# Pacing the Pool queue's x-row and node-info gathers with small memsets into a new scratch tile

A Trainium2 kernel in raw Bass, reviewed for correctness before it was run.

## The reference

~~~python
import numpy as np
import jax
import jax.numpy as jnp
def _softmax(x, axis=-1):
    return jax.nn.softmax(x, axis=axis)
def _gelu(x):
    return jax.nn.gelu(x, approximate=True)
def _silu(x):
    return jax.nn.silu(x)
def _sigmoid(x):
    return jax.nn.sigmoid(x)
def _layernorm(x, axis=-1, eps=1e-05):
    m = jnp.mean(x, axis=axis, keepdims=True)
    v = jnp.var(x, axis=axis, keepdims=True)
    return (x - m) / jnp.sqrt(v + eps)
def _scatter_add(tgt, idx, src, axis=0):
    return tgt.at[idx].add(src)
def _segment_sum(src, seg, n):
    return jax.ops.segment_sum(src, seg, n)
kernel_name = 'mk_gnn_preln_d4_gnn_r64_111ab1'
def setup_inputs(seed: int=0):
    np.random.seed(seed)
    _w = jnp.asarray
    def _rec_inputs():
        import jax
        import jax.numpy as jnp
        _gk = jax.random.key(seed)
        x = -0.000202 + 1 * jax.random.normal(jax.random.fold_in(_gk, 1), (100000, 64), jnp.float32)
        src = jax.random.randint(jax.random.fold_in(_gk, 2), (50000,), 0, 100000, jnp.int32)
        dst = jax.random.randint(jax.random.fold_in(_gk, 3), (50000,), 0, 100000, jnp.int32)
        _o = jnp.argsort(dst, stable=True)
        src = src[_o]
        dst = dst[_o]
        edge_type_16 = jax.random.randint(jax.random.fold_in(_gk, 13), (50000,), 0, 16, jnp.int32)
        return (x, src, dst, edge_type_16)
    x, src, dst, edge_type_16 = _rec_inputs()
    def _L0_gnn_setup():
        import jax, jax.numpy as jnp
        import numpy as np
        N_NODES = 100000
        N_EDGES = 15625
        D_IN = 64
        D_OUT = 64
        N_RELS = 16
        key = jax.random.key(seed)
        k1, k2, k3, k4, k5 = jax.random.split(key, 5)
        feat = jax.random.normal(k1, (N_NODES, D_IN), dtype=jnp.float32)
        weight = jax.random.normal(k2, (N_RELS, D_IN, D_OUT), dtype=jnp.float32) * 0.05
        src = jax.random.randint(k3, (N_EDGES,), 0, N_NODES)
        dst = jax.random.randint(k4, (N_EDGES,), 0, N_NODES)
        etypes = jax.random.randint(k5, (N_EDGES,), 0, N_RELS)
        return {'feat': feat, 'weight': weight, 'src': src, 'dst': dst, 'etypes': etypes}
    _L0_gnn_all = _L0_gnn_setup()
    _L0_gnn_in = {k: v for k, v in _L0_gnn_all.items() if k in ('weight',)}
    del _L0_gnn_all
    def _L1_gnn_setup():
        import jax, jax.numpy as jnp
        import numpy as np
        N_NODES = 100000
        N_EDGES = 25000
        D = 64
        N_LAYERS = 3
        def _sage_conv(x, src, dst, Wl, Wr, b, n_nodes):
            msgs = x[src]
            summed = jax.ops.segment_sum(msgs, dst, num_segments=n_nodes)
            cnt = jax.ops.segment_sum(jnp.ones(src.shape[0], x.dtype), dst, num_segments=n_nodes)
            agg = summed / jnp.maximum(cnt, 1.0)[:, None]
            return agg @ Wl + x @ Wr + b
        key = jax.random.key(seed)
        k1, k2, k3, k4 = jax.random.split(key, 4)
        x = jax.random.normal(k1, (N_NODES, D), dtype=jnp.float32)
        edge_index = jax.random.randint(k2, (2, N_EDGES), 0, N_NODES, dtype=jnp.int64)
        scale = 1.0 / np.sqrt(D)
        Wl = jax.random.normal(k3, (N_LAYERS, D, D), dtype=jnp.float32) * scale
        Wr = jax.random.normal(k4, (N_LAYERS, D, D), dtype=jnp.float32) * scale
        b = jnp.zeros((N_LAYERS, D), dtype=jnp.float32)
        return {'x': x, 'edge_index': edge_index, 'Wl': Wl, 'Wr': Wr, 'b': b}
    _L1_gnn_all = _L1_gnn_setup()
    _L1_gnn_in = {k: v for k, v in _L1_gnn_all.items() if k in ('Wl', 'Wr', 'b')}
    del _L1_gnn_all
    def _L2_gnn_setup():
        import jax, jax.numpy as jnp
        import numpy as np
        N_NODES = 100000
        N_EDGES = 25000
        D_IN = 64
        D_OUT = 64
        key = jax.random.key(seed)
        k1, k2, k3, k4, k5 = jax.random.split(key, 5)
        feat = jax.random.normal(k1, (N_NODES, D_IN), dtype=jnp.float32)
        weight1 = jax.random.normal(k2, (D_IN, D_OUT), dtype=jnp.float32) * (1.0 / np.sqrt(D_IN))
        weight2 = jax.random.normal(k3, (D_IN, D_OUT), dtype=jnp.float32) * (1.0 / np.sqrt(D_IN))
        src = jax.random.randint(k4, (N_EDGES,), 0, N_NODES, dtype=jnp.int32)
        dst = jax.random.randint(k5, (N_EDGES,), 0, N_NODES, dtype=jnp.int32)
        return {'feat': feat, 'weight1': weight1, 'weight2': weight2, 'src': src, 'dst': dst}
    _L2_gnn_all = _L2_gnn_setup()
    _L2_gnn_in = {k: v for k, v in _L2_gnn_all.items() if k in ('weight1', 'weight2')}
    del _L2_gnn_all
    def _L3_gnn_setup():
        import jax, jax.numpy as jnp
        import numpy as np
        N, E_RAND, F_IN = (50000, 12500, 64)
        H1, C1 = (4, 32)
        H2, C2 = (1, 64)
        NEG_SLOPE = 0.2
        def gatv2(x, edge_index, Wl, bl, Wr, br, att, bias, H, C, concat):
            n = x.shape[0]
            src, dst = (edge_index[0], edge_index[1])
            xl = (x @ Wl.T + bl).reshape(n, H, C)
            xr = (x @ Wr.T + br).reshape(n, H, C)
            s = jax.nn.leaky_relu(xl[src] + xr[dst], NEG_SLOPE)
            e = jnp.einsum('ehc,hc->eh', s, att)
            m = jax.ops.segment_max(e, dst, num_segments=n)
            p = jnp.exp(e - m[dst])
            z = jax.ops.segment_sum(p, dst, num_segments=n)
            alpha = p / (z[dst] + 1e-16)
            out = jax.ops.segment_sum(xl[src] * alpha[:, :, None], dst, num_segments=n)
            out = out.reshape(n, H * C) if concat else out.mean(axis=1)
            return out + bias
        key = jax.random.key(seed)
        ks = jax.random.split(key, 16)
        er = jax.random.randint(ks[0], (2, E_RAND), 0, N)
        sl = jnp.tile(jnp.arange(N, dtype=er.dtype)[None, :], (2, 1))
        edge_index = jnp.concatenate([er, sl], axis=1)
        x = jax.random.normal(ks[1], (N, F_IN), dtype=jnp.float32)
        def lin(k, fan_out, fan_in):
            s = 1.0 / np.sqrt(fan_in)
            return jax.random.normal(k, (fan_out, fan_in), dtype=jnp.float32) * s
        inp = {'x': x, 'edge_index': edge_index, 'Wl1': lin(ks[2], H1 * C1, F_IN), 'bl1': jnp.zeros((H1 * C1,), jnp.float32), 'Wr1': lin(ks[3], H1 * C1, F_IN), 'br1': jnp.zeros((H1 * C1,), jnp.float32), 'att1': jax.random.normal(ks[4], (H1, C1), dtype=jnp.float32) * (1.0 / np.sqrt(C1)), 'bias1': jnp.zeros((H1 * C1,), jnp.float32), 'Wl2': lin(ks[5], H2 * C2, H1 * C1), 'bl2': jnp.zeros((H2 * C2,), jnp.float32), 'Wr2': lin(ks[6], H2 * C2, H1 * C1), 'br2': jnp.zeros((H2 * C2,), jnp.float32), 'att2': jax.random.normal(ks[7], (H2, C2), dtype=jnp.float32) * (1.0 / np.sqrt(C2)), 'bias2': jnp.zeros((C2,), jnp.float32)}
        return inp
    _L3_gnn_all = _L3_gnn_setup()
    _L3_gnn_in = {k: v for k, v in _L3_gnn_all.items() if k in ('Wl1', 'bl1', 'Wr1', 'br1', 'att1', 'bias1', 'Wl2', 'bl2', 'Wr2', 'br2', 'att2', 'bias2')}
    del _L3_gnn_all
    return {'x': x, 'src': src, 'dst': dst, 'edge_type_16': edge_type_16, 'L0_gnn_weight': _L0_gnn_in['weight'], 'L1_gnn_Wl': _L1_gnn_in['Wl'], 'L1_gnn_Wr': _L1_gnn_in['Wr'], 'L1_gnn_b': _L1_gnn_in['b'], 'L2_gnn_weight1': _L2_gnn_in['weight1'], 'L2_gnn_weight2': _L2_gnn_in['weight2'], 'L3_gnn_Wl1': _L3_gnn_in['Wl1'], 'L3_gnn_bl1': _L3_gnn_in['bl1'], 'L3_gnn_Wr1': _L3_gnn_in['Wr1'], 'L3_gnn_br1': _L3_gnn_in['br1'], 'L3_gnn_att1': _L3_gnn_in['att1'], 'L3_gnn_bias1': _L3_gnn_in['bias1'], 'L3_gnn_Wl2': _L3_gnn_in['Wl2'], 'L3_gnn_bl2': _L3_gnn_in['bl2'], 'L3_gnn_Wr2': _L3_gnn_in['Wr2'], 'L3_gnn_br2': _L3_gnn_in['br2'], 'L3_gnn_att2': _L3_gnn_in['att2'], 'L3_gnn_bias2': _L3_gnn_in['bias2']}
def reference(x, src, dst, edge_type_16, L0_gnn_weight, L1_gnn_Wl, L1_gnn_Wr, L1_gnn_b, L2_gnn_weight1, L2_gnn_weight2, L3_gnn_Wl1, L3_gnn_bl1, L3_gnn_Wr1, L3_gnn_br1, L3_gnn_att1, L3_gnn_bias1, L3_gnn_Wl2, L3_gnn_bl2, L3_gnn_Wr2, L3_gnn_br2, L3_gnn_att2, L3_gnn_bias2):
    import jax
    import jax.numpy as jnp
    def _L0_gnn_ref(feat, weight, src, dst, etypes):
        import jax, jax.numpy as jnp
        import numpy as np
        N_NODES = 100000
        N_EDGES = 15625
        D_IN = 64
        D_OUT = 64
        N_RELS = 16
        h = feat[src]
        n_rels = weight.shape[0]
        e, d_out = (h.shape[0], weight.shape[2])
        def step(m, rw):
            r, w_r = rw
            mask = jnp.where(etypes == r, 1.0, 0.0).astype(h.dtype)
            m = m + mask[:, None] * (h @ w_r)
            return (m, None)
        m0 = jnp.zeros((e, d_out), dtype=h.dtype)
        m, _ = jax.lax.scan(step, m0, (jnp.arange(n_rels), weight))
        out = jax.ops.segment_sum(m, dst, num_segments=feat.shape[0])
        return out
    def _L1_gnn_ref(x, edge_index, Wl, Wr, b):
        import jax, jax.numpy as jnp
        import numpy as np
        N_NODES = 100000
        N_EDGES = 25000
        D = 64
        N_LAYERS = 3
        def _sage_conv(x, src, dst, Wl, Wr, b, n_nodes):
            msgs = x[src]
            summed = jax.ops.segment_sum(msgs, dst, num_segments=n_nodes)
            cnt = jax.ops.segment_sum(jnp.ones(src.shape[0], x.dtype), dst, num_segments=n_nodes)
            agg = summed / jnp.maximum(cnt, 1.0)[:, None]
            return agg @ Wl + x @ Wr + b
        src, dst = (edge_index[0], edge_index[1])
        n = x.shape[0]
        h = x
        for i in range(N_LAYERS - 1):
            h = _sage_conv(h, src, dst, Wl[i], Wr[i], b[i], n)
            h = jax.nn.relu(h)
        h = _sage_conv(h, src, dst, Wl[-1], Wr[-1], b[-1], n)
        return h
    def _L2_gnn_ref(feat, weight1, weight2, src, dst):
        import jax, jax.numpy as jnp
        import numpy as np
        N_NODES = 100000
        N_EDGES = 25000
        D_IN = 64
        D_OUT = 64
        N = feat.shape[0]
        ones_e = jnp.ones(src.shape[0], dtype=feat.dtype)
        out_deg = jnp.clip(jax.ops.segment_sum(ones_e, src, num_segments=N), 1.0)
        feat_n = feat * jax.lax.rsqrt(out_deg)[:, None]
        h_src = feat_n[src]
        copy_sum = jax.ops.segment_sum(h_src, dst, num_segments=N)
        inner_sum = jax.ops.segment_sum(h_src * feat_n[dst], dst, num_segments=N)
        rst = copy_sum @ weight1 + inner_sum @ weight2
        in_deg = jnp.clip(jax.ops.segment_sum(ones_e, dst, num_segments=N), 1.0)
        rst = rst * jax.lax.rsqrt(in_deg)[:, None]
        return rst
    def _L3_gnn_ref(x, edge_index, Wl1, bl1, Wr1, br1, att1, bias1, Wl2, bl2, Wr2, br2, att2, bias2):
        import jax, jax.numpy as jnp
        import numpy as np
        N, E_RAND, F_IN = (50000, 12500, 64)
        H1, C1 = (4, 32)
        H2, C2 = (1, 64)
        NEG_SLOPE = 0.2
        def gatv2(x, edge_index, Wl, bl, Wr, br, att, bias, H, C, concat):
            n = x.shape[0]
            src, dst = (edge_index[0], edge_index[1])
            xl = (x @ Wl.T + bl).reshape(n, H, C)
            xr = (x @ Wr.T + br).reshape(n, H, C)
            s = jax.nn.leaky_relu(xl[src] + xr[dst], NEG_SLOPE)
            e = jnp.einsum('ehc,hc->eh', s, att)
            m = jax.ops.segment_max(e, dst, num_segments=n)
            p = jnp.exp(e - m[dst])
            z = jax.ops.segment_sum(p, dst, num_segments=n)
            alpha = p / (z[dst] + 1e-16)
            out = jax.ops.segment_sum(xl[src] * alpha[:, :, None], dst, num_segments=n)
            out = out.reshape(n, H * C) if concat else out.mean(axis=1)
            return out + bias
        h = gatv2(x, edge_index, Wl1, bl1, Wr1, br1, att1, bias1, H1, C1, True)
        h = jax.nn.elu(h)
        out = gatv2(h, edge_index, Wl2, bl2, Wr2, br2, att2, bias2, H2, C2, False)
        return out
    edge_index = jnp.stack([src, dst])
    h = jnp.maximum(_layernorm(x, axis=-1), 0.0)
    x = x + _L0_gnn_ref(h, L0_gnn_weight, src, dst, edge_type_16)
    h = jnp.maximum(_layernorm(x, axis=-1), 0.0)
    x = x + _L1_gnn_ref(h, edge_index, L1_gnn_Wl, L1_gnn_Wr, L1_gnn_b)
    h = jnp.maximum(_layernorm(x, axis=-1), 0.0)
    x = x + _L2_gnn_ref(h, L2_gnn_weight1, L2_gnn_weight2, src, dst)
    h = jnp.maximum(_layernorm(x, axis=-1), 0.0)
    x = x + _L3_gnn_ref(h, edge_index, L3_gnn_Wl1, L3_gnn_bl1, L3_gnn_Wr1, L3_gnn_br1, L3_gnn_att1, L3_gnn_bias1, L3_gnn_Wl2, L3_gnn_bl2, L3_gnn_Wr2, L3_gnn_br2, L3_gnn_att2, L3_gnn_bias2)
    return x
_drawn_inputs = setup_inputs
def setup_inputs(seed=0):
    import zlib
    import numpy as np
    out = dict(_drawn_inputs(seed))
    spreads = {'L1_gnn_b': (0.0, 0.1),
     'L3_gnn_bl1': (0.0, 0.314),
     'L3_gnn_br1': (0.0, 0.8),
     'L3_gnn_bias1': (0.0, 0.1),
     'L3_gnn_bl2': (0.0, 0.1),
     'L3_gnn_br2': (0.0, 0.8),
     'L3_gnn_bias2': (0.0, 0.1)}
    factors = {'L3_gnn_Wr1': 8.0, 'L3_gnn_att1': 4.749, 'L3_gnn_Wr2': 8.0, 'L3_gnn_att2': 5.276}
    for name, (base, spread) in spreads.items():
        noise = np.random.default_rng([zlib.crc32(name.encode()), seed]).standard_normal(out[name].shape)
        drawn = base * np.exp(spread * noise) if base else spread * noise
        out[name] = jnp.asarray(drawn.astype(out[name].dtype))
    for name, factor in factors.items():
        out[name] = (out[name] * factor).astype(out[name].dtype)
    return out
~~~

## The kernel before

This version passed the check below.

Parts that the change does not touch are left out, as marked.

~~~python
from contextlib import ExitStack
import numpy as np
import concourse.bass as bass
from concourse import mybir
ALU = mybir.AluOpType
ACT = mybir.ActivationFunctionType
F32 = mybir.dt.float32
F16 = mybir.dt.float16
I32 = mybir.dt.int32
AX_X = mybir.AxisListType.X
P = 128
N = 100000
E = 50000
D = 64
D2 = 2 * D
C = 28
CHUNKS = 14
TURNS = CHUNKS // 2
TILES = C * CHUNKS
ROWS = P * TILES
G4 = 4
GROUPS = C // G4
PC = 14
PCHUNKS = TILES // PC
NP_ = 125
NT = N // NP_
NC = 16
NCHUNKS = NT // NC
NGROUPS = NT // 8
NLAG = 5
NSLOTS = NCHUNKS + NLAG
RELS = 16
HEADS = 4
HI = (N >> 8) + 1
LOB = 2
PAD = 131071
FAR = 131072.0
BIG = 1.0e30
EPS = 1.0e-5
WEIGHT_LOADS = 34
HSLOT = 3 * (HI + 1) + 2 * 256
HCOLS = 4
HTURNS = TILES // (2 * HCOLS)
(DF, DL, JP, JN, WH, PEN_P, PEN_N, CAP_P, CAP_N, FT_ROW, FT_HAS, FT_OUT, INV_FT, RSIN_FT, RSDST_FT,
 MISS, SCR, CNT_C) = range(18)
IX_FT, IX_FTG, IX_LASTQ, IX_LAST, IX_OUT, IX_FT4, IX_LAST4, NEG = range(8)
class Chain:
    def __init__(self, eng, sem):
        self.eng, self.sem, self.n = eng, sem, 0
    def reset(self):
        if self.n:
            self.eng.wait_ge(self.sem, 1)
        self.eng.sem_clear(self.sem)
        self.n = 0
    def __call__(self, ins):
        self.n += 1
        ins.then_inc(self.sem, 1)
        self.eng.wait_ge(self.sem, self.n)
def build_program(nc, x, src, dst, etype, w0, wl, wr, wb, w1, w2, gwl1, gbl1, gwr1, gbr1, gatt1, gbias1,
                  gwl2, gbl2, gwr2, gbr2, gatt2, gbias2, out):
    with ExitStack() as ctx:
        def sb(name, shape, dt=F32):
            return ctx.enter_context(nc.sbuf_tensor(name, shape, dt))
        def dram(name, shape, dt=F32):
            return nc.dram_tensor(name, shape, dt, kind="Internal").ap()
        def rows(name, width=D):
            return dram(name, [P, TILES * width])
        def by_row(t, width=D):
            return t.rearrange("p (t f) -> (p t) f", f=width)
        xsrc, xdst = rows("x_of_src"), rows("x_of_dst")
        states = [dram(f"states{k}", [2 * ROWS, D]) for k in range(3)] + [dram("states3", [3 * ROWS, D])]
        table = [states[k][0:ROWS, :].rearrange("(p t) f -> p (t f)", t=TILES) for k in range(4)]
        table.append(states[3][2 * ROWS:, :].rearrange("(p t) f -> p (t f)", t=TILES))
        lone = [states[k][ROWS:2 * ROWS, :].rearrange("(p t) f -> p (t f)", t=TILES) for k in range(4)]
        total = [rows(f"total{k}") for k in range(5)]
        total_g1, total_g2 = rows("total_gat1", D2), rows("total_gat2")
        resid = [rows(f"resid{k}") for k in range(3)]
        xl1 = rows("xl1_of_src", D2)
        states_l2, table_r2 = dram("states_xl2", [ROWS + 1, D]), rows("table_xr2")
        table_l2 = states_l2[0:ROWS, :].rearrange("(p t) f -> p (t f)", t=TILES)
        xl2 = rows("xl2_of_src")
        dst_line = dram("dst_line", [ROWS + 2, 1], I32)
        node_info = dram("node_info", [P * LOB * HI, 2])
        sort_line, sort_rows = dram("sort_line", [P, 1]), dram("sort_rows", [ROWS, 4], I32)
        def edges(name, dt=F32):
            return sb(name, [P, TILES], dt)
        same, tail, rest = edges("same"), edges("tail"), edges("rest")
        first_seg, last_seg, first_tail = edges("first_seg"), edges("last_seg"), edges("first_tail")
        inv_in, rs_in, rs_src, rs_dst = edges("inv_in"), edges("rs_in"), edges("rs_src"), edges("rs_dst")
        etf = edges("etf")
        tmp = edges("tmp")
        srci, dsti = edges("srci", I32), edges("dsti", I32)
        srcq, dstq = edges("srcq", I32), edges("dstq", I32)
        EE = sb("EE", [P, 3 * HEADS, TILES])
        Ea, Eb, Ec = EE[:, 0:HEADS, :], EE[:, HEADS:2 * HEADS, :], EE[:, 2 * HEADS:, :]
        G = sb("G", [P, 2, C * D])
        XB = sb("XB", [P, 2, C * D])
        HH = sb("HH", [P, 2, C * D2])
        R = sb("R", [P, 2, C * D2])
        O = sb("O", [P, 2, C * D2])
        PG = sb("PG", [P, 2, PC * D])
        AT = sb("AT", [P, 2, 512])
        SX = sb("SX", [P, 2, 1024])
        XC = sb("XC", [P, C * D])
        SQ = sb("SQ", [P, C * D])
        IW = sb("IW", [P, 2, C], I32)
        st = sb("st", [P, 4, C])
        fw = sb("fw", [P, 2, 6, HCOLS])
        info = XC[:, 0:LOB * HI * 2].rearrange("p (l h c) -> p l h c", l=LOB, c=2)
        ident = sb("ident", [P, P])
        iota_h = sb("iota_h", [P, HI + 1], F16)
        relc = sb("relc", [P, RELS // 2])
        ones = sb("ones", [1, P])
        zeroh = sb("zeroh", [P, 512], F16)
        epsc = sb("epsc", [P, 1])
        W0 = sb("W0", [P, RELS // 2, D])
        WD = sb("WD", [P, 3, D])
        WS = sb("WS", [P, 3, D2])
        W12 = sb("W12", [P, D])
        WG1 = sb("WG1", [P, 2 * D2])
        WG2 = sb("WG2", [P, D2])
        BS = sb("BS", [1, 3, D])
        BG2 = sb("BG2", [1, D2])
        ATTD = sb("ATTD", [P, HEADS])
        bl1b = sb("bl1b", [P, D2])
        blc = sb("blc", [P, 2])
        bsc = sb("bsc", [P, 4])
        attb2 = sb("attb2", [P, D])
        bias1c = sb("bias1c", [P, 1])
        bias2b = sb("bias2b", [P, D])
        CARRY = sb("CARRY", [P, P])
        cols = sb("cols", [P, 32])
        colsi = sb("colsi", [P, 8], I32)
        rowz = sb("rowz", [HEADS, 8, P])
        tz = sb("tz", [P, 8, HEADS])
        VB = sb("VB", [P, D])
        PS = ctx.enter_context(nc.psum_tensor("PS", [P, 8, 512], F32))
        def sem(name):
            return ctx.enter_context(nc.semaphore(name))
        bar = sem("phase_ended")
        chv, cha, chp = sem("dve_step"), sem("act_step"), sem("pool_step")
        s_fill, s_const = sem("fills_made"), sem("constants_made")
        s_in, s_w = sem("indices_loaded"), sem("weights_loaded")
        s_line, s_shift = sem("dst_line_stored"), sem("shifted_dst_loaded")
        s_keys = sem("index_columns_made")
        s_order = sem("edges_in_order")
        s_xn = [sem(f"node_rows_loaded{j}") for j in range(7)]
        s_nh, s_nunit, s_nput, s_nadd = sem("node_h_halves"), sem("node_units_made"), sem("node_units_put"), sem("node_rows_added")
        s_nout = [sem(f"node_rows_stored{j}") for j in range(3)]
        s_rscaled = sem("second_operands_scaled")
        s_hot2, s_counted, s_deg = sem("source_one_hots_made"), sem("sources_counted"), sem("out_degree_step")
        s_asked, s_moved = sem("sort_asked_of_pool"), sem("sort_rows_moved")
        s_move, s_place = sem("sort_dma_done"), [sem("records_placed0"), sem("records_placed1")]
        BITS = PAD.bit_length()
        SETUP_ASKS, PASS_ASKS = 3, 2
        g_flat, x_flat = (t.rearrange("p b n -> p (b n)") for t in (G[:], XB[:]))
        record = g_flat[:, 0:4 * TILES].bitcast(I32)
        fields_of = record.rearrange("p (t k) -> p k t", k=4)
        one, zeros, place, as_int = (g_flat[:, (4 + k) * TILES:(5 + k) * TILES] for k in range(4))
        number = x_flat[:, 0:TILES]
        all_sums, before_me, masked = (x_flat[:, TILES + k * P:TILES + (k + 1) * P] for k in range(3))
        few = x_flat[:, TILES + 3 * P:TILES + 3 * P + 8]
        w_record = x_flat[:, TILES + 4 * P:TILES + 4 * P + 4 * C].bitcast(I32)
        w_place = x_flat[:, TILES + 5 * P:TILES + 5 * P + C].bitcast(I32)
        places = place.bitcast(I32)
        s_cols = sem("partition_columns_made")
        s_trans = sem("setup_products_made")
        s_hot, s_binned, s_bins, s_info = sem("one_hots_made"), sem("one_hots_used"), sem("bins_made"), sem("node_info_stored")
        s_pg, s_pst, s_infog = [sem("x_rows_gathered0"), sem("x_rows_gathered1")], [sem("x_rows_stored0"), sem("x_rows_stored1")], sem("info_gathered")
        s_infoc = sem("info_copied")
        s_xc, s_sq, s_var, s_std = sem("ln_centred"), sem("ln_squared"), sem("ln_variance"), sem("ln_deviation")
        s_ld, s_st = [sem("loaded0"), sem("loaded1")], [sem("stored0"), sem("stored1")]
        s_res = [sem("residual_loaded0"), sem("residual_loaded1")]
        s_turned, s_copied = sem("groups_transposed"), sem("transposed_copied")
        s_mult, s_out = sem("groups_multiplied"), sem("products_copied")
        s_ready, s_done = sem("chunk_ready"), sem("chunk_done")
        s_carry = sem("carry_multiplied")
        s_g = [sem("gathered0"), sem("gathered1")]
        s_scan = sem("chunk_scanned")
        s_patch, s_patched = sem("patch_rows_gathered"), sem("patch_rows_scattered")
        s_prep, s_lone = sem("prep_step"), sem("lone_xl2_stored")
        s_exp, s_elu = sem("exponentials_made"), sem("elu_made")
        s_sums, s_leaky, s_scored = sem("score_sums_copied"), sem("leaky_made"), sem("groups_scored")
        s_sm = sem("softmax_step")
        s_flags, s_scaled = sem("scan_flags_made"), sem("scaled_rows_made")
        HC = D2 // 2 * C
        FEATS = R[:, 0, :].rearrange("p (f t) -> p f t", t=C)
        FLAGS = [R[:, 1, k * HC:(k + 1) * HC].rearrange("p (f t) -> p f t", t=C) for k in range(2)]
        PARTS = [XC[:].rearrange("p (f t) -> p f t", t=C), SQ[:].rearrange("p (f t) -> p f t", t=C)]
        s_last = sem("last_tails_known")
        s_near, s_kept_near = [sem(f"att2_rows_gathered{k}") for k in range(4)], [sem(f"att2_rows_stored{k}") for k in range(4)]
        s_scan2, s_rest = sem("dst_rows_spread"), sem("rest_flags_made")
        s_tot = [sem("totals_stored0"), sem("totals_stored1")]
        s_left = sem("left_halves_copied")
        s_rows = [sem("second_operands_stored0"), sem("second_operands_stored1")]
        SM_STEPS = 17
        s_sc = [sem("output_rows_scattered0"), sem("output_rows_scattered1")]
        s_x, s_xd = [sem(f"x_of_src_loaded{k}") for k in range(3)], sem("x_of_dst_loaded")
        s_h, s_turn, s_at = sem("h_halves_made"), sem("rows_and_types_turned"), sem("turned_rows_copied")
        s_mask, s_mhalf, s_mcopy = sem("mask_halves_made"), sem("message_halves_multiplied"), sem("messages_copied")
        s_unit, s_put = sem("edge_units_made"), sem("edge_units_put")
        s_vars, s_devs, s_scales = sem("edge_variances"), sem("edge_deviations"), sem("edge_scales")
        s_escan, s_chain, s_added = sem("messages_summed"), sem("chain_added"), sem("x_of_dst_added")
        s_norm0, s_lnorm3 = sem("table0_halves_made"), sem("lone3_halves_made")
        s_kept = {name: [sem(f"{name}_stored0"), sem(f"{name}_stored1")] for name in ("lone0", "lone1", "lone2", "lone3", "table0")}
        s_kept_res = sem("resid0_stored")
        s_ecarry, s_first = sem("first_carries_made"), sem("first_tail_rows_gathered")
        s_fnorm, s_fput = sem("first_tail_rows_made"), sem("first_tail_rows_scattered")
        CD = C * D
        ALL = GROUPS * CHUNKS
        def edge_units(v):
            made = [("step0", v), ("back2", v - 3)], [("step1", v - 1), ("sum", v - 1), ("back1", v - 2)], [("step2", v - 2), ("back0", v - 1)]
            return [[(stage, u) for stage, u in part if 0 <= u < ALL] for part in made]
        EDGE_UNITS = [unit for v in range(ALL + 3) for part in edge_units(v) for unit in part]
        UNIT_AT = {unit: n for n, unit in enumerate(EDGE_UNITS)}
        EDGE_RING = 3
        MSG = [O[:, k, CD:CD + 256] for k in range(2)]
        LONE = [[O[:, k, CD + 256 * (n + 1):CD + 256 * (n + 2)] for k in range(2)] for n in range(3)]
        STATS = O[:, 0, CD + 1024:CD + 1024 + 6 * C].rearrange("p (c k) -> p c k", k=6)
        LN_AT = CD + 1024 + 6 * C
        DIFF, DIFF2 = (O[:, 0, LN_AT + k * C:LN_AT + (k + 1) * C] for k in range(2))
        LNS = [[O[:, 0, LN_AT + (2 + 5 * kind + k) * C:LN_AT + (3 + 5 * kind + k) * C] for k in range(5)] for kind in range(3)]
        LAST = [O[:, 1, CD + 1024 + k * D:CD + 1024 + (k + 1) * D] for k in range(2)]
        XS = [XB[:, 0, :], XB[:, 1, :], SQ[:]]
        XD = XC[:]
        ident16, types16 = zeroh[:, 512 - P:], tmp[:].bitcast(F16)[:, 0:TILES]
        INFO = EE[:, 0:2, :].rearrange("p k t -> p (k t)").rearrange("p (t c) -> p t c", c=2)
        def quarters(t, h):
            return t.rearrange("p (a h n) -> p h a n", a=2, h=2)[:, h]
        NORMS = [("h", 0)]
        for i in range(CHUNKS + 2):
            NORMS += [("table0", i - 2)] * (0 <= i - 2 < CHUNKS) + [("h", i + 1)] * (i + 1 < CHUNKS) + [("lone3", i - 1)] * (0 <= i - 1 < CHUNKS)
        NORM_AT = {norm: n for n, norm in enumerate(NORMS)}
        KIND = {"h": 0, "table0": 1, "lone3": 2}
        flat = [t.rearrange("p b n -> p (b n)") for t in (R[:], O[:], PG[:], fw[:].rearrange("p b f k -> p b (f k)"))]
        NW = NC * D
        XN = [flat[0][0:NP_, j * NW:(j + 1) * NW] for j in range(7)]
        HN = [flat[1][0:NP_, j * NW:(j + 1) * NW] for j in range(2)]
        RN = [flat[1][0:NP_, (2 + j) * NW:(3 + j) * NW] for j in range(3)]
        NTURNED = [AT[:, k, 0:4 * NP_] for k in range(2)]
        NLONE = [[SX[:, k, 0:4 * NP_] for k in range(2)], [SX[:, k, 512:512 + 4 * NP_] for k in range(2)],
                 [flat[2][:, k * 512:k * 512 + 4 * NP_] for k in range(2)]]
        NSTATS = tmp[0:NP_, 0:6 * NC].rearrange("p (c k) -> p c k", k=6)
        NDIFF = tmp[0:NP_, 6 * NC:7 * NC]
        NLN = [[flat[1][0:NP_, 5 * NW + (5 * b + k) * NC:5 * NW + (5 * b + k + 1) * NC] for k in range(5)] for b in range(2)]
# ... lines 246 to 248 left out
        RSTATS = flat[2][:, 0:6 * C].rearrange("p (c k) -> p c k", k=6)
        RLN = [flat[2][:, (6 + k) * C:(7 + k) * C] for k in range(6)]
        RNORMS = len(NORMS)
        by_feature = lambda t: t.rearrange("p (f t) -> p f t", t=C)
        REST = [by_feature(SQ[:]), by_feature(flat[1][:, 5 * NW + 10 * NC:5 * NW + 10 * NC + CD])]
        NEAR = [G[:, 0, :], G[:, 1, :], HH[:, 0, CD:], HH[:, 1, CD:]]
        NROUNDS = NGROUPS + 4
        NODE_UNITS = [unit for v in range(NROUNDS) for unit in node_units(v)]
        NODE_AT = {unit: n for n, unit in enumerate(NODE_UNITS)}
        BANKS = 8
        HOT_COLS = 7
        HOT_BATCHES = TILES // HOT_COLS // 4
        HOT_P = [SX[:].bitcast(F16)[:, b, 0:HOT_COLS * P].rearrange("p (j n) -> p j n", n=P) for b in range(2)]
        HOT_T = [XB[:].bitcast(F16)[:, b, 0:HOT_COLS * TILES].rearrange("p (j n) -> p j n", n=TILES) for b in range(2)]
        HOT_AT = [flat[3][:, b * 2 * HOT_COLS:(b + 1) * 2 * HOT_COLS].rearrange("p (f j) -> p f j", f=2) for b in range(2)]
        SRC_P, SRC_T = EE[:, 8, :], EE[:, 9, :]
        MASKED = [SX[:].rearrange("p b n -> p (b n)"), EE[:, 6:, :].rearrange("p k t -> p (k t)")[:, 0:2048]]
# ... lines 266 to 271 left out
        LAYERS = [f"layer{k}" for k in range(4)]
# ... lines 273 to 282 left out
        BAR = {name: n for n, name in enumerate(["setup", "bins", "edges", "prep"])}
# ... lines 284 to 288 left out
        AHEAD = 2
        XL = [t.rearrange("p b n -> p (b n)") for t in (G[:], XB[:])]
# ... lines 291 to 311 left out
        def _(sp):
            barrier = Barrier(sp)
            FULL = P - 1
            REST = E - FULL * TILES
# ... lines 316 to 514 left out
            x_nodes, out_nodes = (t.rearrange("(p t) f -> p (t f)", p=NP_) for t in (x, out))
            def load_nodes(k):
                sp.dma_start(XN[k % 7], chunk(x_nodes, k, NW)).then_inc(s_xn[k % 7], 16)
            def node_slot(j):
                if 0 <= j - NLAG < NCHUNKS:
                    sp.wait_ge(s_nadd, j - NLAG + 1)
                    sp.dma_start(chunk(out_nodes, j - NLAG, NW), RN[(j - NLAG) % 3]).then_inc(s_nout[(j - NLAG) % 3], 16)
                    if j - NLAG + 7 < NCHUNKS:
                        load_nodes(j - NLAG + 7)
            def dst_rows(i, b):
                sp.dma_start(XB[:, b, :], chunk(table_r2, CHUNKS - 1 - i, CD)).then_inc(s_ld[b], 16)
            for b in range(2):
                dst_rows(b, b)
            for k in range(7):
                load_nodes(k)
            for i in range(CHUNKS):
                for j in range(4):
                    node_slot(4 * i + j)
                sp.wait_ge(s_done, before["att2", "done"] + 1 + i)
                sp.dma_start(chunk(xl2, CHUNKS - 1 - i, CD), NEAR[i % 4]).then_inc(s_kept_near[i % 4], 16)
                if i + 2 < CHUNKS:
                    dst_rows(i + 2, i % 2)
            for k in range(4):
                sp.wait_ge(s_kept_near[k], 16 * len(range(k, CHUNKS, 4)))
            for k in range(3):
                sp.wait_ge(s_nout[k], 16 * len(range(k, NCHUNKS, 3)))
            barrier()
            barrier()
            def scattered(i, b):
                sp.wait_ge(s_ready, before["sum2", "ready"] + 1 + i)
                sp.wait_ge(s_sc[b], 16 * C * ((i - b) // 2 + 1) if isinstance(i, int) else (i - b) * (8 * C) + 16 * C)
            layer_streams(
                "sum2", lambda c, b: [(G[:, b, :], chunk(xl2, c, CD)), (XB[:, b, :], chunk(resid[2], c, CD))],
                lambda c, b: [(chunk(total_g2, c, CD), R[:, b, 0:CD])], scattered)
            barrier()
            patched("sum2", 1)
            barrier()
        @block.gpsimd
        def _(pool):
            step = Chain(pool, chp)
            pool.memset(dsti[:], PAD).then_inc(s_fill, 1)
            pool.memset(srci[:], PAD).then_inc(s_fill, 1)
            pool.memset(tmp[:].bitcast(I32), 0).then_inc(s_fill, 1)
            pool.memset(colsi[:], -1).then_inc(s_fill, 1)
            pool.memset(WS[:], 0.0).then_inc(s_fill, 1)
            pool.memset(ATTD[:], 0.0).then_inc(s_fill, 1)
            step(pool.memset(ident[:], 0.0))
            pool.affine_select(out=ident[:], in_=ident[:], compare_op=ALU.not_equal, fill=1.0, base=0,
                               pattern=[[-1, P]], channel_multiplier=1).then_inc(s_const, 1)
            step(pool.memset(CARRY[:], 1.0))
            pool.affine_select(out=CARRY[:], in_=CARRY[:], compare_op=ALU.is_gt, fill=0.0, base=0,
                               pattern=[[1, P]], channel_multiplier=-1).then_inc(s_const, 1)
            pool.iota(XC[:, 0:HI + 1].bitcast(I32), pattern=[[1, HI + 1]], base=0, channel_multiplier=0).then_inc(s_const, 1)
            pool.iota(Ea[:, 2, :].bitcast(I32), pattern=[[1, TILES]], base=0, channel_multiplier=TILES).then_inc(s_const, 1)
            pool.memset(PG[:], 0.0).then_inc(s_const, 1)
            def gather(to, table_, idx, bound, signal):
                return pool.indirect_dma_start(to, None, table_, bass.IndirectOffsetOnAxis(ap=idx, axis=0),
                                               bounds_check=bound, oob_is_err=False).then_inc(signal, 16)
            moved = 0
            def move(to, of):
                nonlocal moved
                moved += 1
                pool.dma_start(to, of).then_inc(s_move, 16)
                pool.wait_ge(s_move, 16 * moved)
            pool.wait_ge(s_asked, 1)
            move(sort_line, few[:, 0:1])
            move(few[1:P, 1:2], sort_line[0:P - 1])
            pool.drain().then_inc(s_moved, 1)
            pool.wait_ge(s_asked, 2)
            move(sort_line, few[:, 0:1])
            move(all_sums[0:1, :], sort_line.rearrange("p o -> o p"))
            pool.drain().then_inc(s_moved, 1)
            pool.wait_ge(s_asked, 3)
            disorder = pool.value_load(few[0:1, 3:4].bitcast(I32), min_val=0, max_val=1)
            step.reset()
            with pool.If(disorder > 0):
                step(pool.iota(as_int.bitcast(I32), pattern=[[1, TILES]], base=0, channel_multiplier=TILES))
                step(pool.memset(masked, 1.0))
                step(pool.affine_select(out=before_me, in_=masked, compare_op=ALU.is_gt, fill=0.0, base=0,
                                        pattern=[[-1, P]], channel_multiplier=1))
                pool.nop().then_inc(s_moved, 1)
                with pool.Fori(0, BITS) as bit:
                    step.reset()
                    def settle():
                        step(pool.tensor_tensor(few[:, 7:8], few[:, 7:8], few[:, 7:8], ALU.subtract))
                    def moved_in_pass(n):
                        pool.wait_ge(s_move, bit * (3 * 16) + 16 * (moved + n))
                        settle()
                    pool.wait_ge(s_asked, bit * PASS_ASKS + (SETUP_ASKS + 1))
                    settle()
                    pool.dma_start(sort_line, few[:, 0:1]).then_inc(s_move, 16)
                    moved_in_pass(1)
                    pool.dma_start(all_sums, sort_line.rearrange("p o -> (p o)").partition_broadcast(P)).then_inc(s_move, 16)
                    moved_in_pass(2)
                    pool.drain().then_inc(s_moved, 1)
                    pool.wait_ge(s_asked, bit * PASS_ASKS + (SETUP_ASKS + 2))
                    settle()
                    with pool.Fori(0, TURNS) as it:
                        for b in range(2):
                            step.reset()
                            w = 2 * it + b
                            step(pool.tensor_copy(w_record, record[:, bass.ds(w * (4 * C), 4 * C)]))
                            step(pool.tensor_copy(w_place, places[:, bass.ds(w * C, C)]))
                            for j in range(C):
                                pool.indirect_dma_start(sort_rows, bass.IndirectOffsetOnAxis(ap=w_place[:, j:j + 1], axis=0),
                                                        w_record[:, 4 * j:4 * j + 4], None, bounds_check=ROWS - 1,
                                                        oob_is_err=False).then_inc(s_place[b], 16)
                            pool.wait_ge(s_place[b], bit * (TURNS * 16 * C) + it * (16 * C) + 16 * C)
                            settle()
                    pool.dma_start(record, sort_rows.rearrange("(p t) k -> p (t k)", t=TILES)).then_inc(s_move, 16)
                    moved_in_pass(3)
                    pool.drain().then_inc(s_moved, 1)
                step.reset()
            pool.wait_ge(s_order, 1)
            def keep_rows(turn):
                b, to = turn % 2, (xsrc, xdst)[turn // PCHUNKS]
                pool.wait_ge(s_pg[b], 16 * PC * (turn // 2 + 1))
                pool.dma_start(chunk(to, turn % PCHUNKS, PC * D), PG[:, b, :]).then_inc(s_pst[b], 16)
            for turn in range(2 * PCHUNKS):
                b, idx = turn % 2, (srci, dsti)[turn // PCHUNKS]
                if turn >= 2:
                    pool.wait_ge(s_pst[b], 16 * (turn // 2))
                for j in range(PC):
                    at = turn % PCHUNKS * PC + j
                    gather(PG[:, b, j * D:(j + 1) * D], x, idx[:, at:at + 1], N - 1, s_pg[b])
                    if j == PC // 2 and turn:
                        keep_rows(turn - 1)
            keep_rows(2 * PCHUNKS - 1)
            for b in range(2):
                pool.wait_ge(s_pst[b], 16 * PCHUNKS)
            pool.wait_ge(s_info, 16)
            for t in range(TILES):
                gather(INFO[:, t, :], node_info, srcq[:, t:t + 1], P * LOB * HI - 1, s_infog)
            pool.wait_ge(s_infog, 16 * TILES)
            gather(PG[:, 0, 0:2], node_info, colsi[:, IX_LASTQ:IX_LASTQ + 1], P * LOB * HI - 1, s_patch)
            pool.iota(EE[:, 3, :].bitcast(I32), pattern=[[1, TILES]], base=0, channel_multiplier=TILES)
            pool.drain().then_inc(s_infoc, 1)
            def after(phase):
                pool.wait_ge(bar, 4 * BAR[phase])
            def gathers(phase, table_, idx, free):
                for i in range(CHUNKS):
                    b = i % 2
                    if i >= 2:
                        free(i, i // 2, b)
                    at = (i if phase in LAYERS else CHUNKS - 1 - i) * C
                    for j in range(C):
                        gather(G[:, b, j * D:(j + 1) * D], table_, idx[:, at + j:at + j + 1], table_.shape[0] - 1, s_g[b])
            def scatter(of, table_, idx, bound, signal):
                return pool.indirect_dma_start(table_, bass.IndirectOffsetOnAxis(ap=idx, axis=0), of, None,
                                               bounds_check=bound, oob_is_err=False).then_inc(signal, 16)
            at_tail, to_tail, last_tail = colsi[:, IX_FTG:IX_FTG + 1], colsi[:, IX_FT:IX_FT + 1], colsi[:, IX_LAST:IX_LAST + 1]
            to_tail4, last_tail4 = colsi[:, IX_FT4:IX_FT4 + 1], colsi[:, IX_LAST4:IX_LAST4 + 1]
            after("prep")
            gather(XB[:, 0, 0:D], by_row(resid[0]), at_tail, ROWS - 1, s_first)
            pool.wait_ge(s_fnorm, 1)
            scatter(O[:, 0, 0:D], states[0], to_tail, ROWS - 1, s_fput)
            scatter(XB[:, 0, 0:D], by_row(resid[0]), to_tail, ROWS - 1, s_fput)
            pool.wait_ge(s_fput, 32)
            for k, layer in enumerate(LAYERS):
                normed = k >= 2
                after(layer)
                gathers(layer, states[k][0:2 * ROWS, :], srcq, lambda i, it, b: pool.wait_ge(s_scan, before[layer, "scan"] - 1 + i))
                after(layer + " patch")
                gather(R[:, 0, 0:D], by_row(total[k + 1]), at_tail, ROWS - 1, s_patch)
                gather(HH[:, 0, D:D2], states[k][0:2 * ROWS, :], at_tail, ROWS - 1, s_patch)
                if normed:
                    gather(XB[:, 0, 0:D], by_row(resid[k - 2]), at_tail, ROWS - 1, s_patch)
                    pool.wait_ge(s_done, before[layer, "done"] + CHUNKS + 1)
                else:
                    pool.wait_ge(s_out, before[layer, "group"] + AHEAD + GROUPS * CHUNKS + 1)
                if k < 3:
                    scatter(O[:, 0, 0:D], states[k + 1], to_tail, ROWS - 1, s_patched)
                else:
                    scatter(O[:, 0, 0:D], states[3], to_tail4, 3 * ROWS - 1, s_patched)
                if normed:
                    scatter(XB[:, 0, 0:D], by_row(resid[k - 1]), to_tail, ROWS - 1, s_patched)
            after("att1")
            gather(VB[:], states[3], last_tail4, 3 * ROWS - 1, s_patch)
            gathers("att1", states[3], srci, lambda i, it, b: pool.wait_ge(s_left, i - 1))
            after("sum1 patch")
            gather(HH[:, 0, 0:D2], by_row(total_g1, D2), at_tail, ROWS - 1, s_patch)
            pool.wait_ge(s_out, before["sum1", "group"] + AHEAD + GROUPS * CHUNKS + 1)
            scatter(O[:, 0, 0:D], states_l2, to_tail, ROWS - 1, s_patched)
            scatter(O[:, 0, C * D:C * D + D], by_row(table_r2), to_tail, ROWS - 1, s_patched)
            after("att2")
            gather(VB[:], by_row(table_r2), last_tail, ROWS - 1, s_patch)
            for i in range(CHUNKS):
                if i >= 4:
                    pool.wait_ge(s_kept_near[i % 4], 16 * (i // 4))
                at = (CHUNKS - 1 - i) * C
                for j in range(C):
                    gather(NEAR[i % 4][:, j * D:(j + 1) * D], states_l2, dsti[:, at + j:at + j + 1], ROWS, s_near[i % 4])
            after("sum2")
            for i in range(CHUNKS):
                b = i % 2
                pool.wait_ge(s_ready, before["sum2", "ready"] + 1 + i)
                for j in range(C):
                    scatter(O[:, b, j * D:(j + 1) * D], out, dstq[:, i * C + j:i * C + j + 1], N - 1, s_sc[b])
            after("sum2 patch")
            gather(R[:, 0, 0:D], by_row(total_g2), at_tail, ROWS - 1, s_patch)
            gather(XB[:, 0, 0:D], by_row(resid[2]), at_tail, ROWS - 1, s_patch)
            pool.wait_ge(s_sm, SM_STEPS)
            scatter(O[:, 0, 0:D], out, colsi[:, IX_OUT:IX_OUT + 1], N - 1, s_patched)
            pool.wait_ge(s_patched, counts["patched"])
        @block.vector
        def _(dve):
            step = Chain(dve, chv)
            barrier = Barrier(dve)
            cast, tt, ts = dve.tensor_copy, dve.tensor_tensor, dve.tensor_scalar
            def col(k):
                return cols[:, k:k + 1]
            def coli(k):
                return colsi[:, k:k + 1]
            step(dve.memset(zeroh[:], 0.0))
            step(dve.memset(ones[:], 1.0))
            step(dve.memset(epsc[:], EPS))
            step(dve.memset(HH[:], 0.0))
            step(dve.memset(R[:], 0.0))
            dve.wait_ge(s_const, 5)
            step(cast(iota_h[:], XC[:, 0:HI + 1].bitcast(I32)))
            step(cast(relc[:], XC[:, 0:RELS // 2].bitcast(I32)))
            step(ts(relc[0:D], relc[0:D], 2.0, None, ALU.mult))
            step(ts(relc[D:P], relc[D:P], 2.0, 1.0, ALU.mult, ALU.add))
            dve.wait_ge(s_in, 16 * 6)
            asked = 0
            def ask(ins):
                nonlocal asked
                asked += 1
                ins.then_inc(s_asked, 1)
            step(cast(number, dsti[:]))
            step(dve.memset(few[:], -1.0))
            ask(cast(few[:, 0:1], number[:, TILES - 1:TILES]))
            dve.wait_ge(s_moved, 1)
            step(tt(one[:, 1:], number[:, 0:TILES - 1], number[:, 1:], ALU.is_gt))
            step(tt(one[:, 0:1], few[:, 1:2], number[:, 0:1], ALU.is_gt))
            ask(dve.tensor_reduce(few[:, 0:1], one, AX_X, ALU.max))
            dve.wait_ge(s_moved, 2)
            step(dve.tensor_reduce(few[0:1, 2:3], all_sums[0:1, :], AX_X, ALU.max))
            ask(cast(few[0:1, 3:4].bitcast(I32), few[0:1, 2:3]))
            dve.wait_ge(s_asked, SETUP_ASKS)
            disorder = dve.value_load(few[0:1, 3:4].bitcast(I32), min_val=0, max_val=1)
            step.reset()
            with dve.If(disorder > 0):
                dve.wait_ge(s_moved, 3)
                step(cast(number, as_int.bitcast(I32)))
                for k, of in enumerate((dsti[:], dsti[:], srci[:], tmp[:].bitcast(I32))):
                    step(cast(fields_of[:, k, :], of))
                step(dve.memset(place, 1.0))
                with dve.Fori(0, BITS) as bit:
                    step.reset()
                    key = fields_of[:, 0, :]
                    step(ts(as_int.bitcast(I32), key, 1, None, ALU.bitwise_and))
                    step(cast(one, as_int.bitcast(I32)))
                    step(ts(key, key, 1, None, ALU.logical_shift_right))
                    step(ts(as_int, one, -1.0, 1.0, ALU.mult, ALU.add))
                    step(dve.memset(place, 1.0))
                    step(dve.tensor_tensor_scan(out=zeros, data0=place, data1=as_int, initial=0.0, op0=ALU.mult, op1=ALU.add))
                    cast(few[:, 0:1], zeros[:, TILES - 1:TILES]).then_inc(s_asked, 1)
                    dve.wait_ge(s_moved, bit * PASS_ASKS + 4)
# ... lines 774 to 1918 left out
_INS = ['x', 'src', 'dst', 'edge_type_16', 'L0_gnn_weight', 'L1_gnn_Wl', 'L1_gnn_Wr', 'L1_gnn_b',
# ... lines 1920 to 1922 left out
def kernel(**inputs):
# ... lines 1924 to 1927 left out
    for name in _INS:
        a = np.ascontiguousarray(inputs[name])
        arrays[f"in_{name}"] = a
        args.append(nc.dram_tensor(f"in_{name}", a.shape, mybir.dt.from_np(a.dtype), kind="ExternalInput").ap())
    out = nc.dram_tensor("out_nodes", (N, D), F32, kind="ExternalOutput").ap()
# ... lines 1933 to 1935 left out
~~~

## The change

The change spaces out the long runs of indirect gathers that the Pool engine issues while it fetches the x rows of every edge's endpoints and the per-source node info. A new 128-column scratch tile, `pause`, is filled with zeros after each gather, so that descriptor generation alternates with a short piece of engine work. The data, the indices and all semaphore counts stay as they were.

~~~diff
--- before.py
+++ after.py
@@ -105,8 +105,9 @@
         SQ = sb("SQ", [P, C * D])
         IW = sb("IW", [P, 2, C], I32)
         st = sb("st", [P, 4, C])
         fw = sb("fw", [P, 2, 6, HCOLS])
+        pause = sb("pause", [P, 128])
         info = XC[:, 0:LOB * HI * 2].rearrange("p (l h c) -> p l h c", l=LOB, c=2)
         ident = sb("ident", [P, P])
         iota_h = sb("iota_h", [P, HI + 1], F16)
         relc = sb("relc", [P, RELS // 2])
@@ -636,16 +637,18 @@
                     pool.wait_ge(s_pst[b], 16 * (turn // 2))
                 for j in range(PC):
                     at = turn % PCHUNKS * PC + j
                     gather(PG[:, b, j * D:(j + 1) * D], x, idx[:, at:at + 1], N - 1, s_pg[b])
+                    pool.memset(pause[:], 0.0)
                     if j == PC // 2 and turn:
                         keep_rows(turn - 1)
             keep_rows(2 * PCHUNKS - 1)
             for b in range(2):
                 pool.wait_ge(s_pst[b], 16 * PCHUNKS)
             pool.wait_ge(s_info, 16)
             for t in range(TILES):
                 gather(INFO[:, t, :], node_info, srcq[:, t:t + 1], P * LOB * HI - 1, s_infog)
+                pool.memset(pause[:], 0.0)
             pool.wait_ge(s_infog, 16 * TILES)
             gather(PG[:, 0, 0:2], node_info, colsi[:, IX_LASTQ:IX_LASTQ + 1], P * LOB * HI - 1, s_patch)
             pool.iota(EE[:, 3, :].bitcast(I32), pattern=[[1, TILES]], base=0, channel_multiplier=TILES)
             pool.drain().then_inc(s_infoc, 1)
~~~

## The check

The check is the build for the chip, then a run in the instruction-level simulator with its race detector on. The run must end, and the outputs must be finite and agree with the reference within bounds. The ways it can end:

A. it passes
B. a data race: two accesses to the same memory (SBUF, PSUM or DRAM) that nothing orders, a PSUM bank conflict among them
C. a semaphore race: a wait that different increments can meet, or an increment or clear that is not ordered with a wait and can change what the wait sees
D. deadlock or hang: instructions wait on each other for ever, whether the build finds the cycle, the simulator stops, or the run times out
E. NaN or inf turns up in an output or on the way
F. wrong values: finite, but they differ from the reference by more than the check allows
G. a read of memory that was never written or still holds another tile's data, or an access out of bounds
H. the build refuses the kernel: no space, an operand or instruction that the hardware rules do not allow, or a check of the builder such as low-precision accumulation
I. the chip stops the program with an error

## The review, before the run

**New accesses.** The change adds `pause`, [128, 128] fp32, and two `pool.memset(pause[:], 0.0)` calls. The x-row loop runs 2·PCHUNKS·PC = 2·28·14 = 784 times and the info loop runs TILES = 392 times. That makes 1176 unrolled memsets, all writing the same 512 bytes per partition.

**Least trusted place: the memsets against each other.** None of them has a `then_inc`, and no `step(...)` wraps them as it wraps some other Pool work. Consecutive ones can have only a DMA issue between them, so this is write-after-write on one engine with no semaphore between them.
- A detector that treats every unwaited pair of instructions on one engine as unordered would report it at the second memset.
- Against that, every memset covers the same partitions and bytes, and nothing reads `pause`.
- The Trainium skill's GPSIMD Engine Reference says that each Q7 core serves its own 16 partitions and starts the next instruction after finishing its share of the last. The hazard it describes is a read of another core's partitions. Here each core only overwrites its own zeros in its own order.
- The visible code does not settle the detector's rule. `Chain` waits after dependent and independent work alike.

**SBUF space.** Summing the visible allocations per partition:
- The sixteen [P, TILES] arrays take 25,088 bytes and `EE` takes 18,816.
- `G` and `XB` take 28,672 together; `HH`, `R` and `O` take 86,016.
- `PG`, `AT`, `SX`, `XC` and `SQ` take 33,792.
- The smaller constants, weights, `rowz` and the rest bring the total to about 209,760 bytes.
- With `pause` the total is about 210,272. The skill's SBUF page leaves about 208 KiB, or 212,992 bytes, after the descriptor scratch. Rounding small tensors up to 32 bytes adds only a few hundred bytes. It fits, provided the omitted lines allocate nothing large.

**Layout.** Tensors allocated after `fw` move by 512 bytes, which keeps alignment. The views are built from named tensors (`flat`, `XL`, `INFO`), and none relies on two separate tensors being adjacent.

**Semaphores.** The memsets increment nothing.
- `s_pg[b]` still gets 16·PC per turn, and `keep_rows` waits for `16 * PC * (turn // 2 + 1)`.
- `s_pst[b]` still gets 16 per kept turn. Each parity has 28 turns, which matches the final wait of `16 * PCHUNKS` = 448.
- `s_infog` still reaches `16 * TILES` = 6272.
- `chp` is untouched, so no `Chain` count shifts.

**Buffers in flight.** `PG[:, b, :]` is refilled only after `pool.wait_ge(s_pst[b], 16 * (turn // 2))`. The memset sits after the gather and does not move that wait. The gathers write `PG` and `INFO`, which do not overlap `pause`.

**Deadlock.** A memset waits on nothing, so it adds no edge to any cycle. `pool.drain().then_inc(s_infoc, 1)` waits for slightly more Pool work, all of which finishes. A Vector instruction holding the shared port pair can only delay a memset.

**Hardware rules.** An fp32 memset into SBUF on Pool is already used for `ident`, `CARRY` and `PG`. Neither PSUM nor a control-flow block is involved. Instructions without an increment already exist, such as the `pool.iota(EE[:, 3, :]...)` before that drain.

**Uninitialised reads and numerics.** `pause` is never read and no operand of any computation changes. Outputs should match the previous passing version. Any ordering in the code that the check ran that previously held only through timing would already have been exposed to the detector.

The only open suspicion is how the detector treats unwaited same-engine overwrites. In-order, same-partition writes by each Pool core make a pass the likelier result.

Chances: A 59%, B 34%, C 1%, D 1%, E 0.5%, F 1%, G 0.5%, H 2.5%, I 0.5%.

Forecast: A.

## The result

The version failed with a data race.

~~~text
RaceCondition: Single-core race (core 0)
WRITE(pause) without proper synchronization with prior op WRITE(pause) which is Pool instruction #24, but this WRITE is only synchronized with Pool instructions through #22.
Prior Instruction I-1604 :  PL Memset out=[dt.float32@pause_set:[[128, 128], [1, 128]]] mode=Const constant=0 
Current Instruction I-1608 :  PL Memset out=[dt.float32@pause_set:[[128, 128], [1, 128]]] mode=Const constant=0 
~~~

## The repair

A later version passed the same check. Against the failing version:

~~~diff
--- before.py
+++ after.py
@@ -100,19 +100,19 @@
         O = sb("O", [P, 2, C * D2])
         PG = sb("PG", [P, 2, PC * D])
         AT = sb("AT", [P, 2, 512])
         SX = sb("SX", [P, 2, 1024])
         XC = sb("XC", [P, C * D])
         SQ = sb("SQ", [P, C * D])
         IW = sb("IW", [P, 2, C], I32)
         st = sb("st", [P, 4, C])
         fw = sb("fw", [P, 2, 6, HCOLS])
-        pause = sb("pause", [P, 128])
+        idle = sb("idle", [P, 64])
         info = XC[:, 0:LOB * HI * 2].rearrange("p (l h c) -> p l h c", l=LOB, c=2)
         ident = sb("ident", [P, P])
         iota_h = sb("iota_h", [P, HI + 1], F16)
         relc = sb("relc", [P, RELS // 2])
         ones = sb("ones", [1, P])
         zeroh = sb("zeroh", [P, 512], F16)
         epsc = sb("epsc", [P, 1])
         W0 = sb("W0", [P, RELS // 2, D])
         WD = sb("WD", [P, 3, D])
@@ -565,18 +565,20 @@
             step(pool.memset(CARRY[:], 1.0))
             pool.affine_select(out=CARRY[:], in_=CARRY[:], compare_op=ALU.is_gt, fill=0.0, base=0,
                                pattern=[[1, P]], channel_multiplier=-1).then_inc(s_const, 1)
             pool.iota(XC[:, 0:HI + 1].bitcast(I32), pattern=[[1, HI + 1]], base=0, channel_multiplier=0).then_inc(s_const, 1)
             pool.iota(Ea[:, 2, :].bitcast(I32), pattern=[[1, TILES]], base=0, channel_multiplier=TILES).then_inc(s_const, 1)
             pool.memset(PG[:], 0.0).then_inc(s_const, 1)
             def gather(to, table_, idx, bound, signal):
                 return pool.indirect_dma_start(to, None, table_, bass.IndirectOffsetOnAxis(ap=idx, axis=0),
                                                bounds_check=bound, oob_is_err=False).then_inc(signal, 16)
+            def pause():
+                step(pool.memset(idle[:], 0.0))
             moved = 0
             def move(to, of):
                 nonlocal moved
                 moved += 1
                 pool.dma_start(to, of).then_inc(s_move, 16)
                 pool.wait_ge(s_move, 16 * moved)
             pool.wait_ge(s_asked, 1)
             move(sort_line, few[:, 0:1])
             move(few[1:P, 1:2], sort_line[0:P - 1])
@@ -632,28 +634,28 @@
                 pool.wait_ge(s_pg[b], 16 * PC * (turn // 2 + 1))
                 pool.dma_start(chunk(to, turn % PCHUNKS, PC * D), PG[:, b, :]).then_inc(s_pst[b], 16)
             for turn in range(2 * PCHUNKS):
                 b, idx = turn % 2, (srci, dsti)[turn // PCHUNKS]
                 if turn >= 2:
                     pool.wait_ge(s_pst[b], 16 * (turn // 2))
                 for j in range(PC):
                     at = turn % PCHUNKS * PC + j
                     gather(PG[:, b, j * D:(j + 1) * D], x, idx[:, at:at + 1], N - 1, s_pg[b])
-                    pool.memset(pause[:], 0.0)
+                    pause()
                     if j == PC // 2 and turn:
                         keep_rows(turn - 1)
             keep_rows(2 * PCHUNKS - 1)
             for b in range(2):
                 pool.wait_ge(s_pst[b], 16 * PCHUNKS)
             pool.wait_ge(s_info, 16)
             for t in range(TILES):
                 gather(INFO[:, t, :], node_info, srcq[:, t:t + 1], P * LOB * HI - 1, s_infog)
-                pool.memset(pause[:], 0.0)
+                pause()
             pool.wait_ge(s_infog, 16 * TILES)
             gather(PG[:, 0, 0:2], node_info, colsi[:, IX_LASTQ:IX_LASTQ + 1], P * LOB * HI - 1, s_patch)
             pool.iota(EE[:, 3, :].bitcast(I32), pattern=[[1, TILES]], base=0, channel_multiplier=TILES)
             pool.drain().then_inc(s_infoc, 1)
             def after(phase):
                 pool.wait_ge(bar, 4 * BAR[phase])
             def gathers(phase, table_, idx, free):
                 for i in range(CHUNKS):
                     b = i % 2
~~~

## Why

**The cause.** Two lines write the same tile again and again with nothing to order them. The x-row loop and the info loop each contain `pool.memset(pause[:], 0.0)`. Every copy writes the whole [128, 128] tile. No copy has a `then_inc`, and the first increment after them that covers their completion is on the `pool.drain()` behind both loops, so no wait inside the loops can be tied to a memset's completion.

**How the message arises.** In the x-row loop, the waits on `s_pst[b]` start only at `turn >= 2`, and `keep_rows` is called only once `turn` is non-zero. The 14 trips of turn 0 therefore issue gather, memset, gather, memset with no wait at all.

The gathers increment `s_pg[b]`, but that reports a DMA's data landing, not a memset's completion. Issue order on Pool is all that separates two memsets, and the check does not accept issue order as completion.

The message says this: the prior write is Pool instruction #24, and the current write is known to follow Pool instructions only through #22. Both instructions print as the same `Memset` on `pause_set`, with pattern `[[128, 128], [1, 128]]`. This is a write-after-write with the same value, and the detector does not excuse it.

**What the repair does.** The working lines are `def pause():` with `step(pool.memset(idle[:], 0.0))`, and the two calls of `pause()`. `step` is the Pool block's `Chain`. It adds `ins.then_inc(self.sem, 1)` and then `self.eng.wait_ge(self.sem, self.n)`. Pool goes on only after that memset has completed, so each memset follows the completion of the one before.

The counts hold:
- `step.reset()` runs before `with pool.If(disorder > 0)`, and again as the last line inside it. Whichever path runs, `chp` is zero and `n` restarts at 0.
- The loops then add 2·28·14 = 784 and 392 increments, and the waits rise 1, 2, … to 1176.
- No later Pool line shown uses `step`.

**Cure or silence.** It is a real cure of the reported fault, because the ordering now exists in the program. The detector is not switched off or bypassed. It also makes Pool wait for each memset to complete before it issues the next gather. What that does to timing is not shown.

**Unrelated lines.** Renaming `pause` to `idle` frees the name for the helper. Narrowing 128 columns to 64 changes the size only. A 64-column tile rewritten without a wait would have the same overlap. These changes were not run separately, so this rests on reading the code.

**What the evidence leaves open.** The tool message gives a single finding, so it does not show the info loop being flagged. That loop has the same form, with 392 rewrites and no wait between them. The instruction numbers are not tied to a trip here, and what gives the "#22" is not shown.

## On a chip

Probably no harm: nothing reads `pause`, and every write to it stores zero, so the order of two writes cannot change an output. The Trainium skill's GPSIMD Engine Reference adds that each core works on its own 16 partitions, and the hazard it describes is a read of another core's partitions. It reports no measurement of this write-after-write, so this is an inference from that page and the code.

## The review in hindsight

The review named the cause exactly. Its least trusted place was "the memsets against each other", and it said a detector treating unwaited pairs as unordered "would report it at the second memset". It gave B 34% and still chose A.

The wrong step was closing the doubt with the partition argument: "each core only overwrites its own zeros in its own order". That bears on harm on a chip. The check asks whether completion of the first write is ordered before the second, and the review had no line of code for that.

It then said "`Chain` waits after dependent and independent work alike" and took the detector's rule as unsettled. The Pool block offered further evidence. Its unwaited instructions, such as the opening fills and the two `iota` calls that raise `s_const`, write different tensors or regions. Where bytes are touched again, there is a wait: `step(pool.memset(ident[:], 0.0))` stands before the `affine_select` on `ident`. The nearest relative of the new memset is `settle()`, which rewrites `few[:, 7:8]` each time and is wrapped in `step`. Both of these also read the bytes again, so they do not isolate a pure overwrite.

The review cited `pool.iota(EE[:, 3, :]...)` rightly for instructions without an increment, but it shows only a single write, followed by a drain. It does not show a tile rewritten without a wait. No Pool line shown sets a precedent for that, so the suspicion stayed open and B was the better forecast.

## What to carry to other kernels

In a kernel with hand-placed semaphores, a scratch tile that Pool writes and nothing reads still needs order between its writes to pass this check. Here the race detector reported two overlapping writes on Pool, with the same value, because the second did not wait for the first to complete. When filler or pacing instructions such as these memsets are added on Pool in a loop, check that before the next overwrite there is a wait that covers the last one's completion, or an explicit drain. A semaphore raised by a DMA issued in between does not report the filler's completion.
